# A change to a kernel

A Trainium2 kernel in raw Bass. Each change is traced through the code before it is run; then its result is given, and at the end why.

## The inputs

The reference program's inputs, by name, type and shape:

~~~text
x: float32 [6250, 256]
src: int32 [100000]
dst: int32 [100000]
L0_gnn_W: float32 [256, 256]
L0_gnn_att_src: float32 [8, 32]
L0_gnn_att_dst: float32 [8, 32]
L0_gnn_bias: float32 [256]
L0_mix_wq: float32 [256, 256]
L0_mix_bq: float32 [256]
L0_mix_wk: float32 [256, 256]
L0_mix_bk: float32 [256]
L0_mix_wv: float32 [256, 256]
L0_mix_bv: float32 [256]
L0_mix_wo: float32 [256, 256]
L0_mix_bo: float32 [256]
L0_ffn_Wr: float32 [256, 8]
L0_ffn_br: float32 [8]
L0_ffn_W1: float32 [8, 256, 512]
L0_ffn_b1: float32 [8, 512]
L0_ffn_W2: float32 [8, 512, 256]
L0_ffn_b2: float32 [8, 256]
L0_ffn_gamma: float32 [256]
L0_ffn_beta: float32 [256]
~~~

## The kernel

This version passes the check below. Parts that the changes do not touch are left out, as marked.

~~~python
from contextlib import ExitStack
import concourse.bass as bass
from concourse import mybir
F32 = mybir.dt.float32
I32 = mybir.dt.int32
BF16 = mybir.dt.bfloat16
ALU = mybir.AluOpType
ACT = mybir.ActivationFunctionType
AX_X = mybir.AxisListType.X
P = 128
N, D = 6250, 256
HEADS, FH = 8, 32
# ... lines 13 to 20 left out
CONSTS, WEIGHTS, ROUTE = 16, 12, 33
EXPS = (5, 14, 28)
NT = -(-N // P)
# ... lines 24 to 30 stand in the diff
BODY = 4 * QUAD
ET = 784
EP = ET * P
STEPS = ET + NT - 1
BODIES = STEPS // BODY
SC = -(-STEPS // P)
SW = SC * P
WHOLE = EDGES // P
NB = NT - 1
# ... lines 40 to 45 stand in the diff
PAD_DST = NP - 1
assert STEPS == BODIES * BODY and NT % 16 == 1 and BODIES >= 2 * PAIRS + 4 and CL % 16 == 0
def gps_layer(nc, x, src, dst, gW, g_as, g_ad, g_bias, wq, bq, wk, bk, wv, bv, wo, bo, Wr, br, W1, b1, W2, b2,
              gamma, beta, out, table, src_pad, dst_pad, asrc_tab, smax_tab, xn_d, xa_d, dst_rows, spread):
    with ExitStack() as ctx:
        def sb(name, shape, dt=F32):
            return ctx.enter_context(nc.sbuf_tensor(name, shape, dt))
        def sem(name):
            return ctx.enter_context(nc.semaphore(name))
        bank = [ctx.enter_context(nc.psum_tensor(f"bank{i}", [P, 512], F32)) for i in range(8)]
        xT = sb("xT", [P, C * NP])
        xTv = xT[:].rearrange("p (c n) -> p c n", c=C)
        acc = sb("acc", [P, NT * ROW])
        accx = acc[:, 0:NT * D].rearrange("p (n f) -> p n f", f=D)
        accv = acc[:].rearrange("p (n f) -> p n f", f=ROW)
        aa = sb("aa", [P, NT * 24])
        aav = aa[:].rearrange("p (n k) -> p n k", k=24)
        mr = sb("mr", [P, NT * 2])
        mrv = mr[:].rearrange("p (n k) -> p n k", k=2)
# ... lines 65 to 71 stand in the diff
        wqs, wks, wvs, wos = (sb(n, [P, C, D]) for n in ("wqs", "wks", "wvs", "wos"))
        bks, bvs, bos, gbs, bsum = (sb(n, [1, D]) for n in ("bks", "bvs", "bos", "gbs", "bsum"))
        brs = sb("brs", [1, EXPERTS])
        bqs = sb("bqs", [P, C])
        gam = sb("gam", [P, D])
        bet = sb("bet", [P, D])
        wrs = sb("wrs", [P, C, EXPERTS])
        brow_aa = sb("brow_aa", [1, SW], I32)
        brow_acc = sb("brow_acc", [1, SW], I32)
        dl = sb("dl", [P, SW])
        srci = sb("srci", [P, SW], I32)
        idx = sb("idx", [P, BODY], I32)
        kb = sb("kb", [P, C, HEADS])
        m_sb = sb("m_sb", [P, C, D])
        half = sb("half", [P, 8])
        place = sb("place", [P, 1])
        flag = sb("flag", [1, 1], I32)
        mult7 = sb("mult7", [P, 7])
        pidx7 = sb("pidx7", [P, 7])
        WORK = 17072
        work = sb("work", [P, WORK])
        worki = work[:].bitcast(I32)
        at = [0]
        def area(size, parts=P, ints=False):
            a = at[0]
            at[0] += size
            assert at[0] <= WORK, at[0]
            return (worki if ints else work)[0:parts, a:a + size]
        ld_i, ld_f = area(WHOLE, 1, True), area(WHOLE, 1)
        before, stepk, moved = area(WHOLE, NB), area(SW, NB), area(SW, NB)
# ... lines 102 to 120 left out
        oh = [area(QUAD * P).rearrange("p (t d) -> p t d", t=QUAD) for _ in range(4)]
        oht = [area(QUAD * P).rearrange("p (t e) -> p t e", t=QUAD) for _ in range(2)]
        away = [area(QUAD * P).rearrange("p (t d) -> p t d", t=QUAD) for _ in range(2)]
        dlr = area(BODY * P // 2).bitcast(BF16).rearrange("p (t e) -> p t e", t=BODY)
        et, el = area(QUAD * HEADS).rearrange("p (t k) -> p t k", t=QUAD), area(QUAD * HEADS).rearrange("p (t k) -> p t k", t=QUAD)
        eu = [area(QUAD * HEADS).rearrange("p (t k) -> p t k", t=QUAD) for _ in range(2)]
# ... lines 127 to 136 stand in the diff
        xa = [area(2 * D).rearrange("p (t f) -> p t f", f=D) for _ in range(2)]
        st2 = area(12).rearrange("p (t k) -> p t k", k=6)
        mv2 = [area(4).rearrange("p (t k) -> p t k", k=2) for _ in range(2)]
# ... lines 140 to 150 left out
        const, ld, pads, padded, wts, w_att = (sem(n) for n in ("const", "ld", "pads", "padded", "weights", "w_att"))
        setup_dve, setup_pe, rows_got, watt = (sem(n) for n in ("setup_dve", "setup_pe", "rows_got", "watt"))
        x_in = [sem(f"x_in{i}") for i in range(2)]
        rstd_made, rstd2_made, rstd3_made = (sem(n) for n in ("rstd_made", "rstd2_made", "rstd3_made"))
        stat, xs_made, xn_made, xs_turned, xts_out, xts_kept = (sem(n) for n in ("stat", "xs_made", "xn_made", "xs_turned", "xts_out", "xts_kept"))
        h_made, ht_out, aa_kept, xn_stored = (sem(n) for n in ("h_made", "ht_out", "aa_kept", "xn_stored"))
        stored = [sem(f"table_stored{i}") for i in range(2)]
        rows_turned, srci_made, shift_dve, shift_pe, sm_ready, shift_ready = (sem(n) for n in ("rows_turned", "srci_made", "shift_dve", "shift_pe", "sm_ready", "shift_ready"))
        gen_dve, gen_pe, gen_pool, gen_dma, gen_copy, gen_copy2, gen_got, gen_put, gen_scan, gen_done = (
            sem(n) for n in ("gen_dve", "gen_pe", "gen_pool", "gen_dma", "gen_copy", "gen_copy2", "gen_got", "gen_put",
                             "gen_scan", "gen_done"))
        acc_zero, seeded = sem("acc_zero"), sem("seeded")
# ... lines 163 to 169 stand in the diff
        m_dve, m_pe = sem("m_dve"), sem("m_pe")
        xr_in, q_made, q_out, phiq_made, norm_made, norm_dve, rq_made, rqx_made, rq_spread, qn_made, att_made, xo_made, xo_stored, xo_free = (
            sem(n) for n in ("xr_in", "q_made", "q_out", "phiq_made", "norm_made", "norm_dve", "rq_made", "rqx_made",
                             "rq_spread", "qn_made", "att_made", "xo_made", "xo_stored", "xo_free"))
        den_done, x1_dve, x1_made, y_made, y_turned, y_out, y_used = (sem(n) for n in ("den_done", "x1_dve", "x1_made", "y_made", "y_turned", "y_out", "y_used"))
        xa_in = [sem(f"xa_in{i}") for i in range(2)]
        route_dve, route_pe, route_act, w_picked, w2_scaled = (sem(n) for n in ("route_dve", "route_pe", "route_act", "w_picked", "w2_scaled"))
        hid_made, hid_out, moe_made, yb_made, yb_full, z_made, z_dve, zn_made, zg_made, out_made = (
            sem(n) for n in ("hid_made", "hid_out", "moe_made", "yb_made", "yb_full", "z_made", "z_dve", "zn_made", "zg_made", "out_made"))
        out_stored = [sem(f"out_stored{i}") for i in range(2)]
# ... lines 180 to 192 left out
        def exact_maxima_pool(pool):
# ... lines 194 to 204 left out
            pool.sem_inc(gen_pool, 1)
            with pool.Fori(0, CL // 16) as i:
                pool.tensor_copy(gi, i_src[:, bass.ds(16 * i, 16)]).then_inc(gen_copy, 1)
                pool.wait_ge(gen_copy, 2 * i + 1)
                settle(pool)
                for j in range(16):
                    pool.indirect_dma_start(out=gx[:, j, :], out_offset=None, in_=asrc_tab[:, :],
                                            in_offset=bass.IndirectOffsetOnAxis(ap=gi[:, j:j + 1], axis=0)).then_inc(gen_got, 16)
                pool.wait_ge(gen_got, 256 * i + 256)
                pool.tensor_copy(score[:, bass.ds(16 * i, 16), :], gx).then_inc(gen_copy, 1)
                pool.wait_ge(gen_copy, 2 * i + 2)
                settle(pool)
            pool.sem_inc(gen_pool, 1)
            pool.wait_ge(gen_done, 1)
            with pool.Fori(0, CL // 16) as i:
                pool.tensor_copy(gi, i_to[:, bass.ds(16 * i, 16)]).then_inc(gen_copy2, 1)
                pool.tensor_copy(gx, score[:, bass.ds(16 * i, 16), :]).then_inc(gen_copy2, 1)
                pool.wait_ge(gen_copy2, 2 * i + 2)
                settle(pool)
                for j in range(16):
                    pool.indirect_dma_start(out=smax_tab[:, :], out_offset=bass.IndirectOffsetOnAxis(ap=gi[:, j:j + 1], axis=0),
# ... lines 226 to 230 left out
        def exact_maxima_pe(pe):
            pe.wait_ge(gen_dve, 6)
            for a in range(3):
                last = pe.matmul(bank[0][0:HEADS, a * CH:a * CH + CH], ends[:, a, :], ident[0:CH, 0:CH], start=True, stop=True)
            last.then_inc(gen_pe, 1)
            pe.wait_ge(gen_dve, 12)
            pe.matmul(bank[1][0:CH, 0:HEADS], crow[:, 2, :], ident[0:HEADS, 0:HEADS], start=True, stop=True).then_inc(gen_pe, 1)
        def exact_maxima_dve(dve, linker):
# ... lines 239 to 244 left out
            then(dve.scalar_tensor_tensor(out=i_to, in0=f_step, scalar=FAR, in1=f_dst, op0=ALU.mult, op1=ALU.add))
# ... lines 246 to 248 left out
            then(dve.tensor_copy(ends[:, 1, :], f_dst[:, CL - 1:CL].broadcast_to([CH, HEADS])))
# ... lines 250 to 274 left out
        settled = sem("settled")
        def settle(eng):
            eng.sem_inc(settled, 1)
# ... lines 278 to 284 left out
        def _(sp):
# ... lines 286 to 301 left out
            for k, (t, w) in enumerate(((gam, gamma), (bet, beta))):
                sp.dma_start(t[:], w.rearrange("(a f) -> a f", a=1).broadcast_to([P, D])).then_inc(out_stored[k], 16)
            for k, w in enumerate((g_as, g_ad)):
                sp.dma_start(attb[:, k, :], w.rearrange("(a h) f -> a (h f)", a=1).broadcast_to([P, D])).then_inc(stored[k], 16)
            def store(u, h):
# ... lines 307 to 310 left out
                sp.dma_start(rows_of(xn_d, 8 * g, 8), accx[:, bass.ds(8 * g, 8), :]).then_inc(xn_stored, 16)
            with sp.Fori(0, 2) as u:
                for h in range(2):
                    store(u, h)
                    sp.dma_start(accx[:, bass.ds(16 * u + 16 + 8 * h, 8), :], rows_of(x, 16 * u + 16 + 8 * h, 8)).then_inc(x_in[h], 16)
# ... lines 316 to 324 left out
            sp.wait_ge(dlb_made, 1)
            sp.dma_start(dst_rows.rearrange("(c p) e -> p c e", p=P), dlb).then_inc(dst_rows_out, 16)
            def kv(r, w=2):
                sp.wait_ge(g_made, r + 1)
                if w == 2:
                    sp.dma_start(xg[:, :, 0:D], rows_of(xn_d, 2 * r, 2)).then_inc(xg_in, 16)
                else:
                    sp.dma_start(xg[:, 0, 0:D], xn_d[(NT - 1) * P:NP, :]).then_inc(xg_in, 16)
            def att(r, w=2):
                sp.wait_ge(xo_made, r + 1)
                if w == 2:
                    sp.dma_start(xr, rows_of(x, 2 * r, 2)).then_inc(xr_in, 16)
                else:
                    sp.dma_start(xr[0:LAST, 0, :], x[(NT - 1) * P:N, :]).then_inc(xr_in, 16)
                sp.wait_ge(xo_made, r + 2)
                if w == 2:
                    sp.dma_start(rows_of(xa_d, 2 * r, 2), xo).then_inc(xo_stored, 16)
                else:
                    sp.dma_start(xa_d[(NT - 1) * P:NP, :], xo[:, 0, :]).then_inc(xo_stored, 16)
                sp.wait_ge(xo_stored, 16 * (r + 1))
                sp.sem_inc(xo_free, 1)
# ... lines 346 to 361 left out
            with sp.Fori(0, PAIRS) as u:
                for q in range(2):
                    sp.wait_ge(out_made, 2 * u + q + 1 + 2)
                    sp.dma_start(out[bass.ds((2 * u + q) * P, P), :], ot[q]).then_inc(out_stored[q], 16)
# ... lines 366 to 370 left out
        def _(pool):
# ... lines 372 to 408 left out
            for k, t in enumerate((src_pad, dst_pad)):
                for c in range(SC):
                    pool.indirect_dma_start(out=rows_i[:, k, c, :], out_offset=None, in_=t[:, :],
                                            in_offset=bass.IndirectOffsetOnAxis(ap=tcol_i[:, c:c + 1], axis=0)).then_inc(rows_got, 16)
            pool.wait_ge(wts, 16 * WEIGHTS)
            pool.tensor_add(bsum[:], bos[:], gbs[:]).then_inc(const, 1)
            def keep(i, j, q):
                pool.wait_ge(xts_out, i + 1 + 2)
                pool.tensor_copy(xTv[:, :, bass.ds(i * P, P)], xts[q]).then_inc(xts_kept, 1)
                pool.wait_ge(ht_out, i + 1 + 2)
                pool.tensor_copy(aav[:, bass.ds(i, 1), 0:16], ht[:, j:j + 1, D:HW]).then_inc(aa_kept, 1)
            pool.sem_inc(xts_kept, 2)
            pool.sem_inc(aa_kept, 16)
# ... lines 422 to 438 left out
            pool.sem_inc(sm_ready, 1)
            pool.wait_ge(stored[0], 16 * 5)
            pool.wait_ge(stored[1], 16 * 4)
            def gathers(i):
                for j in range(BODY):
                    if j % QUAD == 0:
                        pool.wait_ge(idx_staged, 4 * i + j // QUAD + 1)
                        pool.wait_ge(summed, BODY * i + j + QUAD)
                        settle(pool)
                    pool.indirect_dma_start(out=gath[:, j, :], out_offset=None, in_=table[:, :],
                                            in_offset=bass.IndirectOffsetOnAxis(ap=idx[:, j:j + 1], axis=0)).then_inc(got[j], 16)
# ... lines 450 to 459 left out
            for e in range(TOPK):
                def pick(out_, tab, k):
                    pool.indirect_dma_start(out=out_, out_offset=None, in_=tab,
                                            in_offset=bass.IndirectOffsetOnAxis(ap=eidx[:, e, k:k + 1], axis=0)).then_inc(w_picked, 16)
# ... lines 464 to 471 left out
            def tail(i, q, u):
# ... lines 473 to 482 left out
                pool.tensor_add(ot[q], zt[q], accv[:, bass.ds(i, 1), 0:D].rearrange("p a f -> p (a f)")).then_inc(out_made, 1)
            pool.wait_ge(w2_scaled, 1)
            pool.sem_inc(out_made, 2)
# ... lines 486 to 490 left out
        def _(act):
            act.sem_inc(xts_out, 2)
            act.sem_inc(ht_out, 2)
# ... lines 494 to 515 left out
            def load_dlr(q, j):
                act.wait_ge(dlr_used, q + 1)
                act.dma_start(dlr[:, QUAD * (j % 4):QUAD * (j % 4) + QUAD, :],
                              dst_rows[bass.ds(QUAD * q, QUAD), :].rearrange("(a t) e -> a t e", a=1).broadcast_to([P, QUAD, P])).then_inc(dlr_in[j % 4], 16)
            def one_hot_far(q):
                act.wait_ge(oh_made, q + 1)
                for t in range(QUAD):
                    last = act.activation(away[1][:, t, :], iota_f[:], ACT.Abs, bias=dl[:, bass.ds(QUAD * q + t, 1)], scale=-1.0)
                last.then_inc(away_made, 1)
            def one_hots(q, j, u):
                act.wait_ge(dlr_in[j % 4], 16 * u + 16)
                act.wait_ge(oht_made, q + 1)
                act.activation(away[0], dlr[:, QUAD * (j % 4):QUAD * (j % 4) + QUAD, :], ACT.Abs, bias=place[:], scale=-1.0).then_inc(dlr_used, 1)
                act.wait_ge(away_made, q + 1)
                act.wait_ge(summed, QUAD * q + QUAD)
                act.activation(oh[j % 4], away[1], ACT.Relu, bias=ones[:, 0:1], scale=-1.0).then_inc(oh_made, 1)
                act.wait_ge(dlr_used, q + 1 + 4)
                act.wait_ge(ad_made, q + 1)
                act.activation(oht[j % 2], away[0], ACT.Relu, bias=ones[:, 0:1], scale=-1.0).then_inc(oht_made, 1)
            def p_of(q, j):
                act.wait_ge(eu_made, q + 1)
# ... lines 537 to 539 left out
            def stage(q, j):
                o = QUAD * (j % 4)
                act.copy(idx[:, o:o + QUAD], srci[:, bass.ds(QUAD * q + BODY, QUAD)]).then_inc(idx_staged, 1)
            def kv_h0(r, w=2):
                n = w * P
                act.wait_ge(k_made, r + 1)
                act.copy(kxs[:, :, 0:n], xTv[:, :, bass.ds(2 * P * r, n)]).then_inc(kx_out, 1)
            def kv_h1(r, w=2):
                act.wait_ge(k_made, r + 2)
                act.wait_ge(phi_made, r + 1)
                act.activation(ea[:, 0:w * D], bank[5][:, 0:w * D], ACT.Exp)
                act.activation(eb[:, 0:w * D], bank[5][:, 0:w * D], ACT.Relu).then_inc(k_out, 1)
            def att_h0(r, w=2):
                n = w * P
                act.wait_ge(q_made, r + 1)
                act.wait_ge(phiq_made, r + 1)
                for m in range(C):
                    sl = slice(m * 2 * P, m * 2 * P + n)
                    act.activation(ea[:, sl], bank[5][:, sl], ACT.Exp, bias=bqs[:, m:m + 1])
                    last = act.activation(eb[:, sl], bank[5][:, sl], ACT.Relu, bias=bqs[:, m:m + 1])
                last.then_inc(q_out, 1)
            def att_h1(r, w=2):
                act.wait_ge(rq_made, r + 1)
                act.wait_ge(rq_spread, r + 1)
                act.copy(rqx[:, 0:w * D].rearrange("p (k f) -> p k f", f=FH),
                         rq[:, 0:w * HEADS].unsqueeze(2).broadcast_to([P, w * HEADS, FH])).then_inc(rqx_made, 1)
            def body(i, early, late, left=2):
                for j in range(4):
                    q = 4 * i + j
                    if j in early:
                        early[j]()
                    if left:
                        one_hot_far(q + 4)
                    if left or j < 2:
                        p_of(q + 2, j + 2)
                    if left:
                        stage(q + 2, j + 2)
                        one_hots(q + 4, j, i + 1)
                        if left > 1:
                            load_dlr(q + 8, j)
                    if j in late:
                        late[j]()
            act.sem_inc(dlr_used, 4)
            act.sem_inc(oht_made, 1)
            act.sem_inc(oh_made, 1)
            act.sem_inc(k_out, 1)
            act.sem_inc(q_out, 1)
            act.wait_ge(dst_rows_out, 16)
            for q in range(4):
                load_dlr(q, q)
            for q in range(4):
                one_hot_far(q)
                one_hots(q, q, 0)
                load_dlr(q + 4, q)
# ... lines 594 to 607 stand in the diff
                act.copy(xTv[:, :, bass.ds(2 * P * r, w * P)],
                         bank[q][:].rearrange("p (c n) -> p c n", c=C)[:, :, 0:w * P]).then_inc(y_out, 1)
            act.sem_inc(y_out, 2)
            with act.Fori(0, PAIRS // 2) as u:
# ... lines 612 to 622 left out
            act.sem_inc(hid_out, 4)
            with act.Fori(0, NT // 4) as g:
# ... lines 625 to 627 left out
        def _(pe):
# ... lines 629 to 631 left out
            for k in range(2):
                last = pe.matmul(bank[k][0:NB, 0:cut[k + 1] - cut[k]], ones[0:1, 0:NB], ld_f[0:1, cut[k]:cut[k + 1]], start=True, stop=True)
            last.then_inc(setup_pe, 1)
            pe.wait_ge(setup_dve, 5)
            for k in range(2):
                pe.matmul(bank[2 + k][0:1, 0:SW // 2], ones[0:NB, 0:1], moved[:, k * SW // 2:(k + 1) * SW // 2], start=True, stop=True)
            for c in range(SC):
                last = pe.matmul(bank[4][:, c:c + 1], moved[:, c * P:c * P + P], ones[0:NB, 0:1], start=True, stop=True)
            last.then_inc(setup_pe, 1)
            pe.sem_inc(xs_turned, 2)
            pe.sem_inc(h_made, 2)
            pe.wait_ge(setup_dve, 8)
            pe.wait_ge(watt, 2)
            def turn(i, q):
                pe.wait_ge(xs_made, i + 1)
                pe.wait_ge(xts_out, i + 1)
                for c in range(C):
                    last = pe.transpose(bank[q][:, c * P:c * P + P], xs[q][:, c * P:c * P + P], ident[:])
# ... lines 650 to 656 left out
            with pe.Fori(0, 3) as u:
# ... lines 658 to 666 left out
            for k in (1, 0):
                for c in range(SC):
                    b = 2 * k + c // 4
                    last = pe.transpose(bank[b][:, c % 4 * P:c % 4 * P + P], rows_f[:, k, c, :], ident[:])
                last.then_inc(rows_turned, 1)
            pe.wait_ge(shift_dve, 2)
            pe.transpose(bank[4][0:16, 0:P], ext, ident[:]).then_inc(shift_pe, 1)
            pe.wait_ge(shift_dve, 4)
            pe.matmul(bank[4][:, 128:144], ones[0:16, :], exd, start=True, stop=True).then_inc(shift_pe, 1)
            pe.wait_ge(shift_dve, 8)
            general = pe.value_load(flag[0:1, 0:1], min_val=0, max_val=1)
            with pe.If(general):
                exact_maxima_pe(pe)
# ... lines 680 to 695 stand in the diff
                pe.wait_ge(weighed, q + 1)
                for t in range(QUAD):
                    pe.wait_ge(added, QUAD * q + t + 1)
                    pe.matmul(bank[SUMS[t]][:, 0:ROW], oh[j % 4][:, t, :], gath[:, 4 * (j % 4) + t, :], start=True, stop=True).then_inc(summed, 1)
# ... lines 700 to 705 stand in the diff
                    for c in range(C):
                        last = pe.matmul(o, kxs[:, c, t * P:t * P + P], wks[:, c, :], start=False, stop=(c == C - 1))
                if ts[-1] == w - 1:
                    last.then_inc(k_made, 1)
            def kv_h2(r, w=2):
# ... lines 711 to 720 stand in the diff
                for c in range(C):
# ... lines 722 to 732 stand in the diff
                last.then_inc(m_pe, 1)
                pe.wait_ge(m_dve, 3)
                for m in range(C):
                    last = pe.matmul(bank[6][:, m * D:m * D + D], kvm[:, m, :], wos[:, m, :], start=True, stop=True)
                last.then_inc(m_pe, 1)
                pe.wait_ge(m_dve, 4)
# ... lines 739 to 744 stand in the diff
                                         start=(c == 0), stop=(c == C - 1))
                last.then_inc(q_made, 1)
            def att_h1(r, w=2):
                pe.wait_ge(phiq_made, r + 2)
                for t in range(w):
                    for m in range(C):
                        last = pe.matmul(bank[5][:, 8 * t:8 * t + 8], ph[:, m * 2 * P + t * P:m * 2 * P + t * P + P], kb[:, m, :],
                                         start=(m == 0), stop=(m == C - 1))
                last.then_inc(norm_made, 1)
            def att_h2(r, w=2):
                pe.wait_ge(rqx_made, r + 1)
                pe.wait_ge(qn_made, r + 1)
                for m in range(C):
# ... lines 758 to 768 stand in the diff
                last.then_inc(att_made, 1)
            def body(i, hooks, last=False):
# ... lines 771 to 800 stand in the diff
            def turn_y(r, q, w=2):
                pe.wait_ge(y_made, r + 1)
                pe.wait_ge(y_out, r + 1)
                for c in range(C):
                    for t in range(w):
                        last = pe.transpose(bank[q][:, c * D + t * P:c * D + t * P + P], ys[q][:, t, c * P:c * P + P], ident[:])
                last.then_inc(y_turned, 1)
                k = P if w == 2 else LAST
                for t in range(w):
                    last = pe.matmul(bank[2][0:1, 0:D], ones[0:k, 0:1], ys[q][0:k, t, :], start=False, stop=(w == 1))
                last.then_inc(y_used, 1)
            with pe.Fori(0, PAIRS // 2) as u:
# ... lines 813 to 816 left out
            for c in range(C):
                last = pe.matmul(bank[3][:, c:c + 1], mrow[0:1, c * P:c * P + P], ones[0:1, 0:1], start=True, stop=True)
# ... lines 819 to 824 left out
            pe.matmul(bank[3][:, 32:36], ones[0:1, :], sel, start=True, stop=True).then_inc(route_pe, 1)
# ... lines 826 to 828 left out
            def experts(g, w=4):
                n = w * P
                for k in range(EJ):
                    e, j = k // FJ, k % FJ
                    pe.wait_ge(hid_out, EJ * g + k + 1)
                    for c in range(C):
                        last = pe.matmul(bank[k % 4][:, 0:n], w1s[:, e, c, j * P:j * P + P], xTv[:, c, bass.ds(4 * P * g, n)],
# ... lines 836 to 844 left out
            with pe.Fori(0, NT // 4) as g:
# ... lines 846 to 848 left out
        def _(dve):
            def linker(s, n=0):
                count = [n]
                def then(ins):
                    count[0] = count[0] + 1
                    ins.then_inc(s, 1)
                    dve.wait_ge(s, count[0])
# ... lines 856 to 869 left out
            for k in range(2):
                for t, width in ((brow_aa, 24), (brow_acc, ROW)):
                    dve.tensor_scalar(t[0:1, k * SW // 2:(k + 1) * SW // 2], bank[2 + k][0:1, 0:SW // 2], float(width), None, ALU.mult)
            then(dve.tensor_copy(bcol, bank[4][:, 0:SC]))
            dve.tensor_scalar(b128, bcol, float(P), None, ALU.mult)
            then(dve.scalar_tensor_tensor(out=tcol, in0=bcol, scalar=-1.0, in1=kcol, op0=ALU.mult, op1=ALU.add))
            then(dve.tensor_scalar(tcol_i, tcol, float(ET - 1), None, ALU.min))
            dve.wait_ge(wts, 16 * WEIGHTS)
            for k in range(2):
                dve.wait_ge(stored[k], 16)
                last = dve.tensor_mul(prod[:, k, :, :], wg[:, :, 0:D], attb[:, k:k + 1, :].broadcast_to([P, C, D]))
# ... lines 881 to 886 left out
            def tile_of(i):
                return accx[:, bass.ds(i, 1), :].rearrange("p a f -> p (a f)")
# ... lines 889 to 900 left out
            def normalize(g, h, width=8):
                dve.wait_ge(rstd_made, g + 1)
                for j in range(width):
# ... lines 904 to 906 left out
                    dve.tensor_scalar(xs[j % 2], xj, mean, rs, ALU.subtract, ALU.mult).then_inc(xs_made, 1)
                    dve.tensor_scalar(xj, xj, mean, rs, ALU.subtract, ALU.mult).then_inc(xn_made, 1)
# ... lines 909 to 914 left out
            with dve.Fori(0, 2) as u:
# ... lines 916 to 924 left out
            dve.tensor_copy(dlb, rows_f[:, 1, :, :]).then_inc(dlb_made, 1)
# ... lines 926 to 935 left out
            then(dve.tensor_scalar(ext[:, 8:16], ext[:, 8:16], -1.0, None, ALU.mult))
            dve.wait_ge(shift_pe, 1)
            then(dve.tensor_reduce(exr, bank[4][0:16, 0:P], AX_X, ALU.max))
            then(dve.tensor_scalar(exd, ident[0:16, 0:16], exr, None, ALU.mult))
            dve.wait_ge(shift_pe, 2)
            then(dve.tensor_copy(exb, bank[4][:, 128:144]))
            dve.tensor_copy(sm, exb[:, 0:8].unsqueeze(1).broadcast_to([P, NT, HEADS]))
# ... lines 943 to 947 left out
            with dve.If(general):
                exact_maxima_dve(dve, linker)
            dve.wait_ge(sm_ready, 1)
# ... lines 951 to 959 stand in the diff
                dve.wait_ge(p_made, q + 1)
                g = gath[:, 4 * (j % 4):4 * (j % 4) + 4, :]
                h = g[:, :, 0:D].rearrange("p t (k f) -> p t k f", f=FH)
                dve.tensor_mul(h, h, g[:, :, D:ROW].unsqueeze(3).broadcast_to([P, QUAD, HEADS, FH])).then_inc(weighed, 1)
            def score_and_add(score_q, js, u, add_q, b):
                def add(t):
                    if add_q is not None:
                        k = QUAD * add_q + t
                        sums = acc[:, bass.ds(b[t], ROW)]
# ... lines 969 to 971 left out
                if score_q is None:
                    for t in range(QUAD):
                        add(t)
                    return
# ... lines 976 to 982 stand in the diff
                dve.scalar_tensor_tensor(out=el, in0=et, scalar=SLOPE, in1=et, op0=ALU.mult, op1=ALU.max).then_inc(e_dve, 1)
                add(1)
                dve.wait_ge(e_dve, 2 * score_q + 2)
                dve.tensor_sub(eu[js % 2], ad[:, :, 8:16], el).then_inc(eu_made, 1)
# ... lines 987 to 990 left out
            def kv_h1(r, w=2):
                dve.wait_ge(k_out, r + 2)
# ... lines 993 to 1016 stand in the diff
                dve.wait_ge(norm_made, r + 1)
                then = linker(norm_dve, r)
                then(dve.tensor_scalar(rq2[:, 0:8 * w], bank[5][:, 0:8 * w], NORM_EPS, None, ALU.add))
                dve.reciprocal(rq[:, 0:8 * w], rq2[:, 0:8 * w]).then_inc(rq_made, 1)
            def att_h3(r, w=2):
                n = w * P
                dve.wait_ge(rq_spread, r + 2)
                dve.wait_ge(att_made, r + 1)
                dve.tensor_mul(halves(qn, n), halves(ph, n), halves(bank[6], n)).then_inc(qn_made, 1)
            def att_h4(r, w=2):
# ... lines 1027 to 1033 stand in the diff
                    q = 4 * i + j
                    more = not (last and j >= 2)
                    score_and_add(q + 2 if more else None, j + 2, i + (j + 2) // 4, q, b[QUAD * j:QUAD * j + QUAD])
                    if j in hooks:
                        hooks[j]()
                    if more:
                        weigh(q + 2, j + 2)
# ... lines 1041 to 1060 stand in the diff
            then(dve.tensor_scalar(den, den, 1e-30, None, ALU.max))
            then(dve.reciprocal(den, den))
            dve.sem_inc(x1_made, 2)
            def x1_of(r, q, u, w=2):
                then = linker(x1_dve, 4 * r)
                t1 = accv[:, bass.ds(2 * r, w), :]
                h = t1[:, :, 0:D].rearrange("p t (k f) -> p t k f", f=FH)
                then(dve.tensor_mul(h, h, t1[:, :, D:ROW].unsqueeze(3).broadcast_to([P, w, HEADS, FH])))
# ... lines 1069 to 1080 left out
            def y_of(r, q, w=2):
                t1 = accv[:, bass.ds(2 * r, w), :]
                dve.wait_ge(rstd2_made, r + 1)
                dve.tensor_copy(mrv[:, bass.ds(2 * r, w), :], mv2[q][:, 0:w, :])
                dve.wait_ge(y_used, r + 1)
                for t in range(w):
                    last = dve.tensor_scalar(ys[q][:, t, :], t1[:, t, 0:D], mv2[q][:, t, 0:1], mv2[q][:, t, 1:2], ALU.subtract, ALU.mult)
# ... lines 1088 to 1094 left out
            with dve.Fori(0, PAIRS // 2 - 1) as u:
# ... lines 1096 to 1098 left out
            def softmax(src_, ex, k, out_, a, then):
# ... lines 1100 to 1104 left out
                then(dve.tensor_scalar(out_, ex, rt[:, a + 1:a + 2], None, ALU.mult))
            def first_greatest(v, top, where, then):
                then(dve.tensor_reduce(top, v, AX_X, ALU.max))
                then(dve.tensor_scalar(rt[:, 72:80], v, top, 100.0, ALU.is_lt, ALU.mult))
# ... lines 1109 to 1112 left out
            then(dve.tensor_scalar(mrow, bank[2][0:1, 0:D], 1.0 / N, None, ALU.mult))
# ... lines 1114 to 1118 left out
            then(dve.tensor_scalar(rt[:, 64:72], rt[:, 26:34], float(N), 1e-30, ALU.mult, ALU.max))
            then(dve.reciprocal(rt[:, 72:80], rt[:, 64:72]))
            then(dve.tensor_scalar(rt[:, 80:88], rt[:, 72:80], CAPACITY, 1.0, ALU.mult, ALU.min))
# ... lines 1122 to 1124 left out
            then(dve.tensor_scalar(rt[:, 104:112], iota_f[0:1, 0:8], sel[:, 2:3], -4.0, ALU.is_equal, ALU.mult))
# ... lines 1126 to 1134 left out
            for e in range(TOPK):
                last = dve.scalar_tensor_tensor(out=eidx[:, e, :], in0=mult7[:], scalar=selb[:, 2 + e:3 + e], in1=pidx7[:], op0=ALU.mult, op1=ALU.add)
# ... lines 1137 to 1143 left out
            dve.scalar_tensor_tensor(out=b2w, in0=b2s[:, 1, :], scalar=selb[:, 1:2], in1=b2w, op0=ALU.mult, op1=ALU.add).then_inc(w2_scaled, 1)
            dve.sem_inc(z_made, 2)
            def finish(i, q):
                x1 = accv[:, bass.ds(i, 1), 0:D].rearrange("p a f -> p (a f)")
                dve.tensor_scalar(yb[q], x1, mr[:, bass.ds(2 * i, 1)], mr[:, bass.ds(2 * i + 1, 1)], ALU.subtract, ALU.mult).then_inc(yb_made, 1)
# ... lines 1149 to 1160 left out
                dve.tensor_scalar(zt[q], zt[q], mv3[:, 0:1], mv3[:, 1:2], ALU.subtract, ALU.mult).then_inc(zn_made, 1)
# ... lines 1162 to 1187 left out
~~~

## The check

Each version is built for the chip and then run in the instruction-level simulator with its race detector on. The run must end, and the outputs must be finite and agree with the reference within bounds. A version can fail by a data race, a semaphore race, a deadlock, NaN or inf, wrong values, a read of memory that it has not written, or a refusal by the build. The simulator fills memory that was never written with NaN and refuses most reads of bytes that still belong to an earlier tile. The race detector takes semaphore waits and drains, with what follows from them, as order. Queue order serves between TensorE's matmuls and transposes, except in the row-tile case below; on another engine it does not order a compute instruction's write after an earlier compute instruction's read, whatever the distance. It also counts as data races, when nothing orders them, two engines on one PSUM bank and 32-partition quadrant, reads included; two matmuls from different row tiles of one tiling mode into one bank and quadrant; and two Pool instructions in which different Q7 cores both read or both write the same 16 partitions, the cores being counted from each operand's start partition. A wait on an engine's compute instruction covers its earlier compute instructions. Most reads of SBUF or PSUM bytes last written under another tensor's name are refused, padding included.

## Change 1, to the kernel above

~~~diff
--- before.py
+++ after.py
@@ -24,7 +24,6 @@
 NP = NT * P
 LAST = N - (NT - 1) * P
 ROW = D + HEADS
-XW = D + 1
 C = D // P
 HW = D + 2 * HEADS
 QUAD = 4
@@ -40,6 +39,7 @@
 CH = 112
 CL = EP // CH
 SUMS = (0, 1, 3, 4)
+AD_AT = 448
 PAIRS = NT // 2
 FJ = HIDDEN // P
 EJ = TOPK * FJ
@@ -65,7 +65,7 @@
         ident = sb("ident", [P, P])
         iota_f = sb("iota_f", [P, P])
         ones = sb("ones", [P, P])
-        zeros = sb("zeros", [P, XW])
+        zeros = sb("zeros", [P, D])
         headmask = sb("headmask", [P, P])
         kbmask = sb("kbmask", [P, C, HEADS])
         wg = sb("wg", [P, C, HW])
@@ -127,10 +127,10 @@
         ev = area(QUAD * HEADS).rearrange("p (t k) -> p t k", t=QUAD)
         kxs = area(2 * D).rearrange("p (c n) -> p c n", c=C)
         ea, eb, ph, qn = area(2 * D), area(2 * D), area(2 * D), area(2 * D)
-        xg = area(2 * XW).rearrange("p (t f) -> p t f", f=XW)
+        xg = area(2 * D).rearrange("p (t f) -> p t f", f=D)
         xr, xo = area(2 * D).rearrange("p (t f) -> p t f", f=D), area(2 * D).rearrange("p (t f) -> p t f", f=D)
         rq, rq2, rqx = area(16), area(16), area(2 * D)
-        kvg = area(C * XW).rearrange("p (m f) -> p m f", m=C)
+        kvg, ksum = area(C * D).rearrange("p (m f) -> p m f", m=C), area(C)
         gT, kvm, ksr = area(C * D), area(C * P).rearrange("p (m f) -> p m f", m=C), area(D, 1)
         at[0] = 0
         ys = [area(2 * D).rearrange("p (t f) -> p t f", f=D) for _ in range(2)]
@@ -163,7 +163,7 @@
         idx_staged, oh_made, oht_made, ad_made, eu_made, eu_pos, p_made, weighed, summed, added = (
             sem(n) for n in ("idx_staged", "oh_made", "oht_made", "ad_made", "eu_made", "eu_pos", "p_made",
                              "weighed", "summed", "added"))
-        e_dve, away_made, dlr_used, dlb_made, dst_rows_out = (sem(n) for n in ("e_dve", "away_made", "dlr_used", "dlb_made", "dst_rows_out"))
+        e_dve, away_made, dlr_used, ksum_added, dlb_made, dst_rows_out = (sem(n) for n in ("e_dve", "away_made", "dlr_used", "ksum_added", "dlb_made", "dst_rows_out"))
         dlr_in = [sem(f"dlr_in{j}") for j in range(4)]
         got = [sem(f"gathered{i}") for i in range(BODY)]
         xg_in, kx_out, k_made, k_out, phi_made, g_made = (sem(n) for n in ("xg_in", "kx_out", "k_made", "k_out", "phi_made", "g_made"))
@@ -594,14 +594,15 @@
                 if q >= 2:
                     p_of(q - 2, q - 2)
                     stage(q - 2, q - 2)
-            with act.Fori(0, PAIRS) as i:
-                body(i, {0: lambda: kv_h0(i)}, {1: lambda: kv_h1(i)})
-            body(PAIRS, {0: lambda: kv_h0(PAIRS, 1)}, {0: lambda: kv_h1(PAIRS, 1)})
-            body(PAIRS + 1, {}, {})
+            body(0, {2: lambda: kv_h0(0)}, {})
+            with act.Fori(1, PAIRS) as i:
+                body(i, {0: lambda: kv_h1(i - 1), 2: lambda: kv_h0(i)}, {})
+            body(PAIRS, {0: lambda: kv_h1(PAIRS - 1), 2: lambda: kv_h0(PAIRS, 1)}, {})
+            body(PAIRS + 1, {0: lambda: kv_h1(PAIRS, 1)}, {})
             A = PAIRS + 2
             with act.Fori(0, PAIRS) as r:
-                body(A + r, {}, {0: lambda: att_h0(r), 2: lambda: att_h1(r)})
-            body(A + PAIRS, {}, {0: lambda: att_h0(PAIRS, 1), 2: lambda: att_h1(PAIRS, 1)}, left=1)
+                body(A + r, {0: lambda: att_h0(r)}, {1: lambda: att_h1(r)})
+            body(A + PAIRS, {0: lambda: att_h0(PAIRS, 1)}, {1: lambda: att_h1(PAIRS, 1)}, left=1)
             body(BODIES - 1, {}, {}, left=0)
             def y_evac(r, q, w=2):
                 act.wait_ge(y_turned, r + 1)
@@ -680,16 +681,16 @@
             pe.wait_ge(shift_ready, 1)
             pe.sem_inc(summed, BODY)
             pe.sem_inc(ad_made, 2)
-            for m in range(C):
-                pe.matmul(bank[6 + m][:, 0:XW], zeros[:, 0:P], zeros[:, :], start=True, stop=False)
+            pe.matmul(bank[6][:], zeros[:, 0:P], zeros[:].unsqueeze(1).broadcast_to([P, C, D]), start=True, stop=False)
             for t in (k_made, g_made, rq_spread, att_made):
                 pe.sem_inc(t, 1)
             def spread_ad(q, j, b):
                 pe.wait_ge(oht_made, q + 1 + 1)
-                if not (isinstance(q, int) and q == 0):
-                    pe.wait_ge(eu_made, q)
+                if not (isinstance(q, int) and q < 2):
+                    pe.wait_ge(eu_made, q - 1)
                 for t in range(QUAD):
-                    last = pe.matmul(bank[2][:, 16 * t:16 * t + 16], oht[j % 2][:, t, :], aa[:, 8:][:, bass.ds(b[t], 16)], start=True, stop=True)
+                    o = AD_AT + 16 * t
+                    last = pe.matmul(bank[2 if j % 2 == 0 else 7][:, o:o + 16], oht[j % 2][:, t, :], aa[:, 8:][:, bass.ds(b[t], 16)], start=True, stop=True)
                 last.then_inc(ad_made, 1)
             def sum_up(q, j):
                 pe.wait_ge(oh_made, q + 1 + 1)
@@ -700,6 +701,7 @@
             def kv_h0(r, ts, w=2):
                 pe.wait_ge(kx_out, r + 1)
                 pe.wait_ge(k_out, r + 1)
+                pe.wait_ge(ksum_added, r + 1)
                 for t in ts:
                     o = bank[5][:, t * D:t * D + D]
                     pe.matmul(o, ones[0:1, :], bks[0:1, :], start=True, stop=False)
@@ -711,10 +713,14 @@
                 k = P if w == 2 else LAST
                 pe.wait_ge(phi_made, r + 2)
                 pe.wait_ge(xg_in, 16 * r + 16)
-                for t in range(w):
-                    for m in range(C):
-                        last = pe.matmul(bank[6 + m][:, 0:XW], ph[0:k, t * D + m * P:t * D + m * P + P], xg[0:k, t, :],
-                                         start=False, stop=(w == 1))
+                for m in range(C):
+                    for t in range(w):
+                        pe.matmul(bank[6][:, m * D:m * D + D], ph[0:k, t * D + m * P:t * D + m * P + P], xg[0:k, t, :],
+                                  start=False, stop=(w == 1 and m == C - 1))
+                for m in range(C):
+                    for t in range(w):
+                        last = pe.matmul(bank[5][:, m:m + 1], ph[0:k, t * D + m * P:t * D + m * P + P], ones[0:k, 0:1],
+                                         start=(t == 0), stop=(t == w - 1))
                 last.then_inc(g_made, 1)
             def m_stage():
                 pe.wait_ge(m_dve, 1)
@@ -722,11 +728,11 @@
                     for m in range(C):
                         pe.transpose(bank[5][:, c * D + m * P:c * D + m * P + P], kvg[:, m, c * P:c * P + P], ident[:])
                 for m in range(C):
-                    last = pe.matmul(bank[6][0:1, m * P:m * P + P], kvg[:, m, D:XW], ident[:], start=True, stop=True)
+                    last = pe.matmul(bank[6][0:1, m * P:m * P + P], ksum[:, m:m + 1], ident[:], start=True, stop=True)
                 last.then_inc(m_pe, 1)
                 pe.wait_ge(m_dve, 2)
                 for m in range(C):
-                    o = bank[7][:, m * P:m * P + P]
+                    o = bank[5][:, m * P:m * P + P]
                     pe.matmul(o, bvs[0:1, m * P:m * P + P], ksr[0:1, m * P:m * P + P], start=True, stop=False)
                     for c in range(C):
                         last = pe.matmul(o, wvs[:, c, m * P:m * P + P], gT[:, c * D + m * P:c * D + m * P + P], start=False, stop=(c == C - 1))
@@ -739,6 +745,8 @@
             def att_h0(r, w=2):
                 n = w * P
                 pe.wait_ge(q_out, r + 1)
+                if not (isinstance(r, int) and r == 0):
+                    pe.wait_ge(xo_made, r)
                 for m in range(C):
                     for c in range(C):
                         last = pe.matmul(bank[5][:, m * 2 * P:m * 2 * P + n], wqs[:, c, m * P:m * P + P], xTv[:, c, bass.ds(2 * P * r, n)],
@@ -758,11 +766,12 @@
                     for t in range(w):
                         last = pe.transpose(bank[6][:, m * 2 * P + t * P:m * 2 * P + t * P + P], rqx[:, t * D + m * P:t * D + m * P + P], ident[:])
                 last.then_inc(rq_spread, 1)
-            def att_h3(r, w=2):
+            def att_h3(r, rqs, w=2):
                 pe.wait_ge(qn_made, r + 2)
+                pe.wait_ge(rq_made, rqs)
                 pe.wait_ge(xo_made, r + 1)
                 for t in range(w):
-                    o = bank[7][:, t * D:t * D + D]
+                    o = bank[5][:, t * D:t * D + D]
                     pe.matmul(o, ones[0:1, :], bsum[0:1, :], start=True, stop=False)
                     for m in range(C):
                         last = pe.matmul(o, qn[:, m * 2 * P + t * P:m * 2 * P + t * P + P], m_sb[:, m, :], start=False, stop=(m == C - 1))
@@ -771,30 +780,32 @@
                 b = blocks_of(mybir.EngineType.PE, brow_aa, 24, BODY * i + 3 * QUAD, QUAD if last else BODY)
                 for j in range(4):
                     q = 4 * i + j
+                    if not (last and j >= 1):
+                        spread_ad(q + 3, j + 3, b[QUAD * j:QUAD * j + QUAD])
                     if not (last and j == 3):
                         sum_up(q + 1, j + 1)
-                    if not (last and j >= 1):
-                        spread_ad(q + 3, j + 3, b[QUAD * j:QUAD * j + QUAD])
                     if j in hooks:
                         hooks[j]()
             b = blocks_of(mybir.EngineType.PE, brow_aa, 24, 0, 3 * QUAD)
             for q in range(3):
                 spread_ad(q, q, b[QUAD * q:QUAD * q + QUAD])
             sum_up(0, 0)
-            with pe.Fori(0, PAIRS) as i:
-                body(i, {0: lambda: kv_h0(i, (0,)), 1: lambda: kv_h0(i, (1,)), 3: lambda: kv_h2(i)})
-            body(PAIRS, {0: lambda: kv_h0(PAIRS, (0,), 1), 2: lambda: kv_h2(PAIRS, 1)})
-            body(PAIRS + 1, {0: m_stage})
+            def ks(r, w=2):
+                return {2 + t: lambda t=t: kv_h0(r, (t,), w) for t in range(w)}
+            body(0, ks(0))
+            with pe.Fori(1, PAIRS) as i:
+                body(i, {**ks(i), 1: lambda: kv_h2(i - 1)})
+            body(PAIRS, {**ks(PAIRS, 1), 1: lambda: kv_h2(PAIRS - 1)})
+            body(PAIRS + 1, {1: lambda: kv_h2(PAIRS, 1), 2: m_stage, 3: lambda: att_h0(0)})
             A = PAIRS + 2
-            def first(r, w=2):
-                return {0: lambda: att_h0(r, w), 1: lambda: att_h1(r, w), 3: lambda: att_h2(r, w)}
-            def both(r, w=2):
-                return {**first(r, w), 2: lambda: att_h3(r - 1)}
-            body(A, first(0))
-            with pe.Fori(1, PAIRS) as r:
-                body(A + r, both(r))
-            body(A + PAIRS, both(PAIRS, 1))
-            body(BODIES - 1, {1: lambda: att_h3(PAIRS, 1)}, last=True)
+            def att(r, w=2, w_next=2):
+                return {0: lambda: att_h1(r, w), 1: lambda: att_h3(r - 1, r + 1), 2: lambda: att_h2(r, w), 3: lambda: att_h0(r + 1, w_next)}
+            body(A, {**att(0), 1: lambda: None})
+            with pe.Fori(1, PAIRS - 1) as r:
+                body(A + r, att(r))
+            body(A + PAIRS - 1, att(PAIRS - 1, 2, 1))
+            body(A + PAIRS, {**att(PAIRS, 1), 3: lambda: None})
+            body(BODIES - 1, {1: lambda: att_h3(PAIRS, PAIRS + 1, 1)}, last=True)
             pe.wait_ge(added, STEPS + 4)
             pe.matmul(bank[2][0:1, 0:D], zeros[:, 0:1], zeros[:, 0:D], start=True, stop=False)
             pe.sem_inc(y_used, 2)
@@ -951,9 +962,10 @@
             then(dve.tensor_add(sm, sm, aav[:, :, 8:16]))
             dve.scalar_tensor_tensor(out=aav[:, :, 16:24], in0=sm, scalar=SLOPE, in1=sm, op0=ALU.mult, op1=ALU.max).then_inc(shift_ready, 1)
             dve.memset(acc[:], 0.0).then_inc(acc_zero, 1)
-            dve.memset(xg[:, :, D:XW], 1.0).then_inc(acc_zero, 1)
+            dve.memset(ksum, 0.0).then_inc(acc_zero, 1)
             dve.wait_ge(acc_zero, 2)
             dve.sem_inc(added, 4)
+            dve.sem_inc(ksum_added, 2)
             for t in (phi_made, phiq_made, qn_made, xo_made, xo_free):
                 dve.sem_inc(t, 1)
             def weigh(q, j):
@@ -976,7 +988,7 @@
                 for t in range(QUAD):
                     dve.wait_ge(got[4 * (js % 4) + t], 16 * u + 16)
                 dve.wait_ge(ad_made, score_q + 1 + 2)
-                ad = bank[2][:, 0:16 * QUAD].rearrange("p (t k) -> p t k", t=QUAD)
+                ad = bank[2 if js % 2 == 0 else 7][:, AD_AT:AD_AT + 16 * QUAD].rearrange("p (t k) -> p t k", t=QUAD)
                 dve.tensor_add(et, gath[:, 4 * (js % 4):4 * (js % 4) + 4, D:ROW], ad[:, :, 0:8]).then_inc(e_dve, 1)
                 add(0)
                 dve.wait_ge(e_dve, 2 * score_q + 1)
@@ -993,24 +1005,28 @@
                 dve.wait_ge(g_made, r + 1)
                 dve.scalar_tensor_tensor(out=ph[:, 0:w * D], in0=ea[:, 0:w * D], scalar=1.0, in1=eb[:, 0:w * D],
                                          op0=ALU.min, op1=ALU.add).then_inc(phi_made, 1)
+            def kv_h2(r):
+                dve.wait_ge(g_made, r + 2)
+                dve.wait_ge(ksum_added, r + 2)
+                dve.tensor_add(ksum, ksum, bank[5][:, 0:C]).then_inc(ksum_added, 1)
             def m_stage():
                 then = linker(m_dve)
                 dve.wait_ge(g_made, PAIRS + 2)
+                dve.wait_ge(ksum_added, PAIRS + 1 + 2)
+                then(dve.tensor_copy(kvg, bank[6][:].rearrange("p (m f) -> p m f", m=C)))
                 for m in range(C):
-                    last = dve.tensor_copy(kvg[:, m, :], bank[6 + m][:, 0:XW])
-                then(last)
-                for m in range(C):
-                    dve.tensor_scalar(kb[:, m, :], kbmask[:, m, :], kvg[:, m, D:XW], None, ALU.mult)
+                    dve.tensor_scalar(kb[:, m, :], kbmask[:, m, :], ksum[:, m:m + 1], None, ALU.mult)
                 dve.wait_ge(m_pe, 1)
                 dve.tensor_copy(gT, bank[5][:])
                 then(dve.tensor_copy(ksr, bank[6][0:1, 0:D]))
                 dve.wait_ge(m_pe, 2)
-                then(dve.tensor_mul(kvm, bank[7][:, 0:D].rearrange("p (m f) -> p m f", m=C), headmask[:].unsqueeze(1).broadcast_to([P, C, P])))
+                then(dve.tensor_mul(kvm, bank[5][:, 0:D].rearrange("p (m f) -> p m f", m=C), headmask[:].unsqueeze(1).broadcast_to([P, C, P])))
                 dve.wait_ge(m_pe, 3)
                 then(dve.tensor_copy(m_sb[:], bank[6][:].rearrange("p (m f) -> p m f", m=C)))
             def att_h1(r, w=2):
                 n = w * P
                 dve.wait_ge(q_out, r + 2)
+                dve.wait_ge(qn_made, r + 1)
                 dve.scalar_tensor_tensor(out=halves(ph, n), in0=halves(ea, n), scalar=1.0, in1=halves(eb, n),
                                          op0=ALU.min, op1=ALU.add).then_inc(phiq_made, 1)
             def att_h2(r, w=2):
@@ -1027,7 +1043,7 @@
                 dve.wait_ge(att_made, r + 2)
                 dve.wait_ge(xr_in, 16 * r + 16)
                 dve.wait_ge(xo_free, r + 1)
-                dve.tensor_add(xo[:, 0:w, :], bank[7][:, 0:w * D].rearrange("p (t f) -> p t f", f=D), xr[:, 0:w, :]).then_inc(xo_made, 1)
+                dve.tensor_add(xo[:, 0:w, :], bank[5][:, 0:w * D].rearrange("p (t f) -> p t f", f=D), xr[:, 0:w, :]).then_inc(xo_made, 1)
             def body(i, hooks, last=False):
                 b = blocks_of(mybir.EngineType.DVE, brow_acc, ROW, BODY * i, BODY)
                 for j in range(4):
@@ -1041,20 +1057,22 @@
             for q in range(2):
                 score_and_add(q, q, 0, None, None)
                 weigh(q, q)
-            with dve.Fori(0, PAIRS) as i:
-                body(i, {2: lambda: kv_h1(i)})
-            body(PAIRS, {1: lambda: kv_h1(PAIRS, 1)})
-            body(PAIRS + 1, {0: m_stage})
+            body(0, {})
+            with dve.Fori(1, PAIRS) as i:
+                body(i, {0: lambda: kv_h1(i - 1), 2: lambda: kv_h2(i - 1)})
+            body(PAIRS, {0: lambda: kv_h1(PAIRS - 1), 2: lambda: kv_h2(PAIRS - 1)})
+            def end_of_kv():
+                kv_h2(PAIRS)
+                m_stage()
+            body(PAIRS + 1, {0: lambda: kv_h1(PAIRS, 1), 2: end_of_kv})
             A = PAIRS + 2
-            def first(r, w=2):
-                return {1: lambda: att_h1(r, w), 2: lambda: att_h2(r, w)}
-            def both(r, w=2):
-                return {**first(r, w), 0: lambda: att_h3(r - 1), 3: lambda: att_h4(r - 1)}
-            body(A, first(0))
+            def att(r, w=2):
+                return {0: lambda: att_h1(r, w), 1: lambda: att_h2(r, w), 2: lambda: att_h4(r - 1), 3: lambda: att_h3(r, w)}
+            body(A, {**att(0), 2: lambda: None})
             with dve.Fori(1, PAIRS) as r:
-                body(A + r, both(r))
-            body(A + PAIRS, both(PAIRS, 1))
-            body(BODIES - 1, {0: lambda: att_h3(PAIRS, 1), 2: lambda: att_h4(PAIRS, 1)}, last=True)
+                body(A + r, att(r))
+            body(A + PAIRS, att(PAIRS, 1))
+            body(BODIES - 1, {2: lambda: att_h4(PAIRS, 1)}, last=True)
             dve.wait_ge(added, STEPS + 4)
             then = linker(den_done)
             den = accv[:, :, D:ROW]
~~~

### Trace

1. Diff, hunk by hunk.
 - `XW` goes and `AD_AT = 448` comes in. `zeros` is now [P, D], `xg` 2*D wide, and `kvg` C*D wide with a separate `ksum` of C columns.
 - New semaphore `ksum_added`, seeded with 2. `ksum` is cleared in place of the ones column of `xg`.
 - ACT: `kv_h0` moves to step 2, `kv_h1` to step 0 of the next body. Both `att` hooks move.
 - PE: bank 6 alone holds the KV sum. `spread_ad` alternates banks 2 and 7 and waits `eu_made, q - 1`. `kv_h2` also writes column sums into bank 5. `m_stage` and `att_h3` use bank 5 instead of bank 7. `spread_ad` now precedes `sum_up`, and the hooks are rescheduled.
 - DVE: a new `kv_h2` adds bank 5 to `ksum`; `m_stage`, `att_h1` and `att_h4` change, and the hooks are rescheduled.

2. Sizes and operands. `AD_AT + 16*QUAD` = 448 + 64 = 512, so `ad` ends at the bank's end. The opening matmul into bank 6 reads `zeros` broadcast to [P, 2, 256], 512 columns, one full bank. `xg` and `kvg` each lose 2 columns and `ksum` takes 2, so the work area shrinks. `ksum` is zeroed under `acc_zero` before its first read.

3. Does the alternating `ad` bank leave a collision? For `spread_ad(q)` the wait is `eu_made >= q-1`. Score q-2 is the (q-1)-th to finish, and its `tensor_sub` is the last reader of the same-parity bank. At q=2: `eu_made >= 1`, score 0 done, bank 2. At q=3: 2, score 1 done, bank 7. DVE picks the bank by `js % 2` with js = j+2, and PE by j+3 for q+3, so parities agree. The `oht` buffer is held by `ad_made >= q+1` with seed 2, which means spread q-2 is complete. No collision here.

4. Does the new PE order block? At step q, PE needs `eu_made >= q+2`, which is score q+1 from DVE step q-1. Score q+1 needs `ad_made >= q+4`, reached by spread q+1 at PE step q-2. `sum_up(q+1)` needs the adds of q at DVE step q, whose score q+2 needs spread q+2 from PE step q-1. The loop is acyclic.

5. Bank 6 accumulation: one `start=True` opens it and all later matmuls use `start=False`. The start flags in `kv_h2`'s bank 5 column sums only clear the bits of finished columns, m=0 before m=1, and leave their data. The sums are sound in themselves.

6. Bank 5 users in the KV phase, for pair r:
 - PE `kv_h0(r)` writes k at body r, steps 2 and 3;
 - ACT `kv_h1(r)` reads it at body r+1, step 0, and DVE makes `ph`;
 - PE `kv_h2(r)` writes columns 0:2 at body r+1, step 1, and raises `g_made` to r+2;
 - DVE `kv_h2(r)` reads `bank[5][:, 0:C]` at body r+1, step 2;
 - PE `kv_h0(r+1)` writes columns 0:256 at body r+1, step 2.
 The last two need an order. Which wait supplies it?

7. The candidate is `pe.wait_ge(ksum_added, r + 1)` in `kv_h0`. Values: seed 2; DVE `kv_h2(0)` makes 3, `kv_h2(1)` makes 4, and the last, `kv_h2(PAIRS)`, makes PAIRS+3, which matches `m_stage`'s `PAIRS + 1 + 2`. For `kv_h0(0)` the wait is 1, met. For `kv_h0(1)` it is 2, already met by the seed, although the read in `kv_h2(0)` is only finished at 3. A middle pair, r=10, waits for 11, which is `kv_h2(8)`, whereas `kv_h2(9)` gives 12. The wait covers pair r-2, one short.

8. Could another wait close it at r=1? PE, body 1, step 2, q=6:
 - `spread_ad(9)` waits `eu_made >= 8`, which is score 7, DVE step 5.
 - `sum_up(7)` waits `weighed >= 8`, which is `weigh(7)`, DVE step 5, and `added` 29 to 32. These are the adds of q=6 (4 + 24 + t + 1), inside `score_and_add` and so before the DVE hook.
 - `kv_h0(1,(0,))` waits `kx_out >= 2`. ACT's `kv_h0(1)` is an early hook of step 6 and waits only `k_made >= 2`, from PE body 0. ACT's previous one-hots need `summed` and `ad_made` from PE, and its earlier `p_of(7)` needs `eu_made` from DVE step 5.
 - `k_out >= 2` is ACT `kv_h1(0)`, before PE's column sums.
 DVE's `hooks[2]` runs after `score_and_add` and before `weigh(8)`. The first DVE signal after the read is `ksum_added` 3 or `weighed` 9, and PE meets `weighed >= 9` only in `sum_up(8)` at step 7. That covers t=1 but not t=0. The left-out end of `score_and_add` still runs before the hook, so it cannot signal this read's end.

9. Consequence: `pe.matmul(o, ones[0:1, :], bks[0:1, :], start=True...)` into bank 5 columns 0:256 is unordered with DVE's `tensor_add(ksum, ksum, bank[5][:, 0:C])`. The bytes overlap at columns 0 and 1, and the bank and quadrants are the same. The Trainium skill's page "PSUM — Partial Sum Buffer" calls a TensorE write beside a VectorE read of one bank and quadrant a collision, with no arbitration by the chip. DVE also waits `got` and `e_dve` there, none of which PE sees afterwards.

10. Remaining places. Attention phase, bank 5:
 - `att_h0(r)` waits `xo_made >= r`; with seed 1 that is `att_h4(r-2)`, the exact last reader before q(r) when issued at step 3.
 - `att_h1` waits `phiq_made >= r+2`, after ACT's reads.
 - `att_h3(r-1, r+1)` waits `rq_made >= r+1`, after the norm of r is read.
 - `att_h4` waits `att_made`.
 - `ph` reuse is held by `qn_made >= r+1`.
 In `m_stage`, bank 5 is read before `m_dve` 2 and 3, which PE awaits, and `att_h0(0)` follows `m_dve` 4. These close.

11. Weighing: no space, operand or deadlock fault appears, and the `ad` and attention hand-offs are tight. The short `ksum_added` wait leaves the first conflict at body 1, on every schedule as far as ordering goes. A detector that takes semaphores as order should report PE against DVE on bank 5. Wrong `ksum` values would come only after that. The forecast is a data race.

Verdict before the run: it fails with a data race (chance of passing: 4 in 100).

### Result

The version failed with a data race.

~~~text
PsumBankConflict: PSUM bank conflict (core 0): DVE READ(bank5) and the earlier PE WRITE(bank5) both use PSUM bank 5, partitions 0-31, and nothing orders them: the earlier instruction is PE instruction #311 and engine DVE is only synchronized with PE instructions through #302.
Prior Instruction I-3385 :  PE Matmult wait:S[ksum_added]>=R[PE_tmp_3312] out=[dt.float32@bank5_set:[[512, 128], [1, 256]]] in=[dt.float32@bks_set:[[256, 1], [1, 256]], dt.float32@ones_set:[[128, 1], [1, 128]]] start_tensor_calc=True stop_tensor_calc=False tile_size=(32, 128) tile_position=(0, 0) 
Current Instruction I-6187 : DVE TensorTensor wait:S[ksum_added]>=R[DVE_tmp_6038] out=[dt.float32@work_set+14656:[[17072, 128], [1, 2]]] in=[dt.float32@work_set+14656:[[17072, 128], [1, 2]], dt.float32@bank5_set:[[512, 128], [1, 2]]] op=AluOpType.add  update:S[ksum_added]++1
~~~

## Trying a fix

Steps 7 and 8 found it. PE's I-3385 (#311) is the `bks` matmul of `kv_h0`, carrying the `ksum_added` wait; DVE's I-6187 is the `tensor_add` of `kv_h2`, synchronized with PE only through #302. Counting pair r-1's read takes r + 2, on PE's wait.

~~~diff
--- before.py
+++ after.py
@@ -702,5 +702,5 @@
                 pe.wait_ge(kx_out, r + 1)
                 pe.wait_ge(k_out, r + 1)
-                pe.wait_ge(ksum_added, r + 1)
+                pe.wait_ge(ksum_added, r + 2)
                 for t in ts:
                     o = bank[5][:, t * D:t * D + D]
~~~

With seed 2, `kv_h2(r-1)` on DVE brings `ksum_added` to r + 2, so the matmul now follows the last read of bank 5, and r=0 is met by the seed. The new risk is a deadlock: that read needs only `g_made` r + 1, from PE one step earlier, and scores and sums already issued, so no cycle appears. `m_stage` keeps its count. A second fault in the attention phase or in a left-out line remains possible. Chance of passing: 88 in 100.

The patched version passed the check.

The pass confirms that `r + 2` on PE's wait orders the two accesses and that the longer wait blocks nothing in the simulator; the patched version was not run on a chip. It cures the fault and adds no order beyond what the shared bank needs: the whole change stays, and only the overlap of `kv_h0(r)` with the read in `kv_h2(r-1)` goes. The printed code shows no other place to mend.

## Why change 1 failed

The deciding rule is in the check's text and on the Trainium skill's page "PSUM — Partial Sum Buffer": a TensorE write and a VectorE read may not meet in one bank and quadrant, so a wait must order them. Before the change DVE had no such read of bank 5; the sums lay in the extra column of banks 6 and 7.

A chip is exposed too (not run): overlap raises `PSUM_COLLISION`, and an early write replaces columns 0 and 1, spoiling `ksum`.

The trace in hindsight. Steps 6 to 9 decided it, and they hold: the list of bank 5 users, the seed against the wait, and the search for another covering wait. The failing run settles that no left-out line orders the pair. Step 8 touched the left-out end of `score_and_add` but reasoned only from its place before the hook. The pass of the patched version supports steps 3, 4 and 10 as far as the simulator goes.

To carry over. When a PSUM bank gains a new reader and a seeded semaphore to guard it, compute the count after the read of pair r-1 and compare it with what the next writer waits for, starting at the first trip where the seed could satisfy the wait. If the count waited for is short, look for another wait of the writer that covers the read before calling it a race.
